# A change to a kernel

A Trainium2 kernel in raw Bass. Each change is traced through the code before it is run; then its result is given, and at the end why.

## The inputs

The reference program's inputs, by name, type and shape:

~~~text
x: float32 [1250, 1024]
src: int32 [20000]
dst: int32 [20000]
edge_weight: float32 [20000]
L0_gnn_qmask: float32 [50, 60, 2]
L0_gnn_W1: float32 [1024, 512]
L0_gnn_b1: float32 [512]
L0_gnn_gate_w: float32 [4, 1024, 1]
L0_gnn_gate_b: float32 [4, 1]
L1_gnn_bias: float32 [1024]
L2_gnn_W: float32 [1024, 1024]
L2_gnn_b: float32 [1024]
L3_gnn_W: float32 [1024, 1024]
L3_gnn_a: float32 [1, 2048]
~~~

## The kernel

This version passes the check below. Parts that the changes do not touch are left out, as marked.

~~~python
from contextlib import ExitStack
import concourse.bass as bass
from concourse import mybir
ALU = mybir.AluOpType
ACT = mybir.ActivationFunctionType
AX_X = mybir.AxisListType.X
F32 = mybir.dt.float32
F32R = mybir.dt.float32r
BF16 = mybir.dt.bfloat16
F16 = mybir.dt.float16
I32 = mybir.dt.int32
I16 = mybir.dt.int16
P = 128
D = 1024
HID = 512
GATES = 4
N = 1250
E = 20000
T = -(-N // P)
NP = T * P
KT = D // P
WT_TILES = KT
WIN = 32
QW = P // WIN
WINDOWS = T * QW
CHUNKS = 5
CAP = CHUNKS * P
EP = 125
EC = E // EP
GENERAL_CHUNKS = E // (EP * CHUNKS)
HALF = NP // 2
HT = T // 2
BANK = 512
GRP = 2
GROUPS = T // GRP
GC = GRP * P
SLOTS = 5
TANH_LEAD = 3
AL_FIRST = T - 2
EARLY = 2
DG = 8
SEL_PARTS = 5
LN_STEPS = 7
EPS_LN = 1e-5
EPS_GAT = 1e-5
SLOPE = 0.1
LOGIT_FLOOR = -887.2
KIB = 1024
def build_program(nc, x, src, dst, edge_weight, w1, b1, gate_w, gate_b, bias1, w2, b2, w3, att, out):
# ... lines 50 to 52 left out
    R_Y = base
    R_W = R_Y + 80 * KIB
    R_C = R_W + 64 * KIB
    R_X = R_C + T * NP * 2
    R_S = R_X + 32 * KIB
    places = [R_S]
    def at(name, shape, dtype, offset):
        return nc.alloc_sbuf_tensor_at(name, shape, dtype, offset=offset)
    def small(name, shape, dtype):
        size = 4 if dtype in (F32, F32R, I32) else 2
        for n in shape[1:]:
            size *= n
        offset = places[0]
        places[0] = -(-(offset + size) // 32) * 32
        assert places[0] <= limit, name
        return at(name, shape, dtype, offset)
    def sem(name):
        return ctx.enter_context(nc.semaphore(name))
    def sems(name, n):
        return [sem(f"{name}{i}") for i in range(n)]
    ps = ctx.enter_context(nc.psum_tensor("ps", [P, 8 * BANK], F32))
    x1_dram = nc.dram_tensor("x_after_0", (NP, D), F32).ap()
    x2_dram = nc.dram_tensor("x_after_1", (NP, D), F32).ap()
    x3_dram = nc.dram_tensor("x_after_2", (NP, D), F32).ap()
    count_dram = nc.dram_tensor("count_rows", (NP, NP), I16).ap()
    wt_dram = nc.dram_tensor("weight_rows", (NP, D), F32).ap()
# ... lines 79 to 97 left out
    PIECE = HALF * 4
# ... lines 99 to 110 left out
    top = at("top", [P, GC], F32R, R_X + 24 * KIB + SLOTS * GC * 4)
    low = at("low", [P, GC], F32R, R_X + 25 * KIB + SLOTS * GC * 4)
    slot = [R_X + 16 * KIB + 2 * KIB * s if s < 4 else R_Y + 2 * KIB * s for s in range(T)]
    att_e = [at(f"att_e{s}", [P, GC], F32, slot[s]) for s in range(T)]
    att_lo = [at(f"att_lo{s}", [P, GC], F32R, slot[s]) for s in range(T)]
    att_hi = [at(f"att_hi{s}", [P, GC], F32R, slot[s] + KIB) for s in range(T)]
    al_all = at("al_all", [P, NP], F32, R_X)
    e_part = at("e_part", [P, GC], F32, R_X + 5 * KIB)
    e_sum = at("e_sum", [P, GC], F32, R_X + 6 * KIB)
    gat_sums = [at(f"gat_sums{j}", [P, D], F32, R_Y + (32 + 4 * j) * KIB) for j in range(GRP)]
    elu_neg = [at(f"elu_neg{j}", [P, D], F32, R_Y + (40 + 4 * j) * KIB) for j in range(GRP)]
    countT = at("countT", [P, T, NP], I16, R_C)
    count = at("count", [P, T, NP], I16, R_C)
    o = [R_W]
    def build(name, shape, dtype):
        size = 4 if dtype in (F32, I32) else 2
        for n in shape[1:]:
            size *= n
        offset = o[0]
        o[0] += -(-size // 32) * 32
        assert o[0] <= R_C, name
        return at(name, shape, dtype, offset)
    onehot = [[build(f"onehot{c}_{j}", [P, NP], BF16) for j in range(QW)] for c in range(2)]
    onehot += [[at(f"onehot{c}_{j}", [P, NP], BF16, R_Y + 20 * KIB + ((c - 2) * QW + j) * NP * 2) for j in range(QW)]
               for c in range(2, CHUNKS)]
    sel = [build(f"sel{b}", [P, 4, QW * CHUNKS, WIN], BF16) for b in range(2)]
    iota_f = build("iota_f", [P, NP], F32)
    iota_h = build("iota_h", [P, NP], F16)
    count_f = [build(f"count_f{b}", [P, NP], F32) for b in range(2)]
    count_row = [build(f"count_row{b}", [P, NP], I16) for b in range(2)]
    weight_row = [build(f"weight_row{b}", [P, D], F32) for b in range(2)]
    ends_raw = [build(f"ends_raw{b}", [P, 2, QW * CHUNKS], I32) for b in range(2)]
    ends = [build(f"ends{b}", [P, 2, QW * CHUNKS], F32) for b in range(2)]
    ew = [build(f"ew{b}", [P, QW * CHUNKS], F32) for b in range(2)]
    ew_rest = [build(f"ew_rest{b}", [P, 2, QW * CHUNKS], F32) for b in range(2)]
    ew_part = [build(f"ew_part{b}", [P, 3, QW * CHUNKS], BF16) for b in range(2)]
    dst_raw = at("dst_raw", [P, EC], I32, R_W + 60 * KIB)
    dst_h = at("dst_h", [P, EC], F16, R_W + 61 * KIB)
    below = at("below", [P, EC, WINDOWS], BF16, R_W + 40 * KIB)
    ident = small("ident", [P, P], F32)
    ones = small("ones", [P, P], F32)
    zeros = small("zeros", [P, P], BF16)
    stats = [small(f"stats{b}", [P, 2, 6], F32) for b in range(2)]
    mv = [small(f"mv{b}", [P, 2], F32) for b in range(2)]
    ln = [small(f"ln{b}", [P, 6], F32) for b in range(2)]
# ... lines 156 to 162 left out
    firsts = small("firsts", [P, WINDOWS], F16)
    starts = small("starts", [P, WINDOWS], I32)
    captured = small("captured", [P, 1], F32)
    complete = small("complete", [P, 1], I32)
    gb = small("gb", [P, GATES], F32)
    u = small("u", [P, T], F32)
# ... lines 169 to 178 left out
    dst_ready = sem("dst_ready")
    consts_done = sem("consts_done")
    xin_landed = sems("xin_landed", 2)
    ln_chain = sem("ln_chain")
# ... lines 183 to 198 left out
        def __init__(self, n):
            self.n = n
        def pairs(self, i):
            return HT * self.n + i
        def tiles(self, t):
            return T * self.n + t
# ... lines 205 to 221 left out
    countT_ready = sem("countT_ready")
    count_row_ready = sem("count_row_ready")
    count_stored = sems("count_stored", 2)
    weights_stored = sems("weights_stored", 2)
# ... lines 226 to 302 left out
    NHALF = [1, 2, 2, 2]
    W_RAW = [w1_raw, wt_raw, w_raw, w_raw]
    W_HI = [w1_hi, wt_hi, w_hi, w_hi]
    W_LO = [w1_lo, wt_lo, w_lo, w_lo]
    TRANSPOSED = ps[:, 6 * BANK:8 * BANK]
    PRODUCTS = [ps[:, (2 + 2 * b) * BANK:(4 + 2 * b) * BANK] for b in range(2)]
    PRODUCT = [PRODUCTS, PRODUCTS, PRODUCTS, PRODUCTS[::-1]]
    def rows(t):
        return bass.ds(t * P, P)
    def split_act(act, d, ks):
        for k in ks:
            if k % 2 == 0:
                act.wait_ge(w_landed[k // 2], 16 * (d.n + 1))
            nc.scalar.activation(W_HI[d.n][:, k, :], W_RAW[d.n][:, k, :], ACT.Copy).then_inc(w_hi_ready, 1)
    def split_dve(dve, d, ks):
        for k in ks:
            dve.wait_ge(w_hi_ready, KT * d.n + k + 1)
            nc.vector.tensor_tensor(W_LO[d.n][:, k, :], W_RAW[d.n][:, k, :], W_HI[d.n][:, k, :].bitcast(F32),
                                    ALU.subtract).then_inc(w_lo_ready, 1)
    def stats_dve(dve, d, i, b):
        t = 2 * i + b
        dve.wait_ge(xin_landed[b], 16 * d.pairs(i + 1))
        for half in range(2):
            nc.vector.bn_stats(stats[b][:, half, :], xin[b][:, half * 512:(half + 1) * 512]).then_inc(ln_chain, 1)
        settled(dve, ln_chain, LN_STEPS * d.tiles(t) + 2)
        nc.vector.bn_aggr(mv[b][:, :], stats[b][:, :, :].rearrange("p a s -> p (a s)")).then_inc(ln_chain, 1)
        dve.wait_ge(ln_chain, LN_STEPS * d.tiles(t) + 3)
        nc.vector.tensor_scalar(ln[b][:, 0:1], mv[b][:, 1:2], EPS_LN, None, ALU.add).then_inc(var_ready, 1)
# ... lines 331 to 343 left out
    def root_act(act, d, i, b):
        act.wait_ge(var_ready, d.tiles(2 * i + b + 1))
        nc.scalar.activation(ln[b][:, 1:2], ln[b][:, 0:1], ACT.Sqrt).then_inc(root_ready, 1)
    def h_act(act, d, i, b):
        act.wait_ge(scale_ready, d.tiles(2 * i + b + 1))
        nc.scalar.activation(xin[b][:, :], xin[b][:, :], ACT.Relu, bias=ln[b][:, 3:4],
                             scale=ln[b][:, 5:6]).then_inc(h_ready, 1)
    def transposed_act(act, d, i, b):
        t = 2 * i + b
        act.wait_ge(h_transposed[b], d.pairs(i + 1))
        nc.scalar.activation(hT_hi[b][:, :, :].rearrange("p k m -> p (k m)"), TRANSPOSED,
                             ACT.Copy).then_inc(hT_hi_ready, 1)
    def transposed_dve(dve, d, i, b):
        t = 2 * i + b
        dve.wait_ge(hT_hi_ready, d.tiles(t + 1))
        nc.vector.tensor_tensor(hT_lo[b][:, :, :].rearrange("p k m -> p (k m)"), TRANSPOSED,
                                hT_hi[b][:, :, :].rearrange("p k m -> p (k m)").bitcast(F32),
                                ALU.subtract).then_inc(hT_lo_ready, 1)
    def transpose_pe(pe, d, i, b):
        t = 2 * i + b
        pe.wait_ge(h_ready, d.tiles(t + 1))
        pe.wait_ge(hT_lo_ready, d.tiles(t))
        for k in range(KT):
            last = nc.tensor.transpose(TRANSPOSED[:, k * P:(k + 1) * P], xin[b][:, k * P:(k + 1) * P], ident[:, :])
        last.then_inc(h_transposed[b], 1)
# ... lines 369 to 414 left out
        def two_tiles(i, behind=(None, None)):
            for b in range(2):
                stats_dve(dve, d, i + 1, b)
                transposed_dve(dve, d, i + b, 1 - b)
                scale_dve(dve, d, i + 1, b)
                finish(i, b)
                if behind[b] is not None:
                    behind[b]()
# ... lines 423 to 475 left out
    def load_weights(eng, d, dram):
        for q in range(4):
            eng.dma_start(W_RAW[d.n][:, 2 * q:2 * q + 2, :],
                          dram[2 * q * P:(2 * q + 2) * P, :].rearrange("(k p) n -> p k n", p=P)
                          ).then_inc(w_landed[q], 16)
    def settled(eng, semaphore, value):
        eng.wait_ge(semaphore, value)
        eng.sem_inc(settles, 1)
    @block.sync
    def _(sp):
# ... lines 486 to 496 left out
        def load_edges(i, b):
            for j in range(QW):
                start = sp.value_load(starts[0:1, bass.ds(QW * (2 * i + b) + j, 1)], min_val=0, max_val=E - CAP)
                cols = slice(j * CHUNKS, (j + 1) * CHUNKS)
                for to, of in ((ends_raw[b][:, 0, cols], src), (ends_raw[b][:, 1, cols], dst), (ew[b][:, cols], edge_weight)):
                    sp.dma_start(to, of[bass.ds(start, CAP)].rearrange("(p c) -> p c", c=CHUNKS)).then_inc(ends_landed[b], 16)
# ... lines 503 to 519 left out
        with sp.If(whole == 0):
            sp.sem_inc(gen_stored, 1)
            with sp.Fori(0, T) as a:
# ... lines 523 to 528 left out
                settled(sp, gen_row_ready, a + 1)
                sp.dma_start(count_dram[rows(a), :], count_row[0][:, :]).then_inc(gen_stored, 16)
                sp.dma_start(wt_dram[rows(a), :], weight_row[0][:, :]).then_inc(gen_stored, 16)
                settled(sp, gen_stored, 32 * (a + 1) + 1)
# ... lines 533 to 542 left out
        def load_x1(i):
            for b in range(2):
                settled(sp, half_stored[b], 16 * (i + 1))
                if not isinstance(i, int) or i > 0:
                    settled(sp, h_transposed[b], d.pairs(i))
                sp.dma_start(xin[b][:, :], x1_dram[rows(2 * i + b), :]).then_inc(xin_landed[b], 16)
# ... lines 549 to 569 left out
        def load_x3(i):
            for b in range(2):
                settled(sp, agg_stored[b], 16 * (i + 1))
                settled(sp, h_transposed[b], d.pairs(i))
                sp.dma_start(xin[b][:, :], x3_dram[rows(2 * i + b), :]).then_inc(xin_landed[b], 16)
        def load_count(i):
            sp.dma_start(count[:, bass.ds(2 * i, 2), :], count_dram[bass.ds(2 * i * P, 2 * P), :].rearrange("(t p) s -> p t s", p=P)
                         ).then_inc(count_landed, 16)
# ... lines 578 to 586 left out
        def load3(i, b):
            sp.dma_start(xres[b][:, :], x3_dram[rows(2 * i + b), :]).then_inc(gat_landed[b], 16)
        def store3(i, b):
            settled(sp, gat_added, 2 * i + b + 1)
            sp.dma_start(out[rows(2 * i + b), :], xres[b][:, :]).then_inc(gat_stored[b], 16)
            settled(sp, gat_stored[b], 16 * (i + 1))
# ... lines 593 to 598 left out
                load3(i + 1, b)
        store3(HT - 1, 0)
        for half in range(2):
            sp.wait_ge(gat_added, T + half)
            cols = slice(half * HID, (half + 1) * HID)
            sp.dma_start(out[(T - 1) * P:N, cols], xres[1][0:N - (T - 1) * P, cols]).then_inc(gat_stored[1], 16)
        sp.wait_ge(gat_stored[1], 16 * (HT + 1))
    @block.gpsimd
    def _(pool):
        nc.gpsimd.memset(ones[:, :], 1.0).then_inc(consts_done, 1)
        nc.gpsimd.memset(zeros[:, :], 0.0).then_inc(consts_done, 1)
        pool.wait_ge(consts_done, 1)
        nc.gpsimd.affine_select(out=ident[:, :], in_=ones[:, :], pattern=[[-1, P]], compare_op=ALU.is_equal, fill=0.0,
                                base=0, channel_multiplier=1).then_inc(consts_done, 1)
        nc.gpsimd.memset(ones_h[:, :], 1.0).then_inc(consts_done, 1)
        nc.gpsimd.iota(firsts[:, :], [[WIN, WINDOWS]], base=0, channel_multiplier=0,
                       allow_small_or_imprecise_dtypes=True).then_inc(firsts_done, 1)
        pool.wait_ge(dst_landed, 16)
        nc.gpsimd.tensor_copy(dst_h[0:EP, :], dst_raw[0:EP, :]).then_inc(dst_ready, 1)
        nc.gpsimd.iota(iota_f[:, :], [[1, NP]], base=0, channel_multiplier=0,
                       allow_small_or_imprecise_dtypes=True).then_inc(iota_done, 1)
        pool.wait_ge(iota_done, 1)
        nc.gpsimd.tensor_copy(iota_h[:, :], iota_f[:, :]).then_inc(iota_done, 1)
        d = dense[0]
        def first_half(i, b, n):
            if not isinstance(i, int) or i > 0:
                settled(pool, stored[b], 16 * d.pairs(i))
            pool.dma_start(xres[b][0:n, 0:HID], x[bass.ds((2 * i + b) * P, n), 0:HID]).then_inc(res_landed[b], 16)
            settled(pool, res_landed[b], 16 * d.pairs(i + 1))
            settled(pool, product_read[b], d.pairs(i + 1))
            nc.gpsimd.tensor_tensor(xres[b][:, 0:HID], xres[b][:, 0:HID], g[:, bass.ds(2 * i + b, 1), :].rearrange("p a n -> p (a n)"),
                                    ALU.add).then_inc(res_added, 1)
            settled(pool, res_added, d.tiles(2 * i + b + 1))
            pool.dma_start(x1_dram[rows(2 * i + b), 0:HID], xres[b][:, 0:HID]).then_inc(stored[b], 16)
# ... lines 633 to 637 left out
        def weight_parts(i, b):
# ... lines 639 to 641 left out
            whole, rest, part = ew[b], ew_rest[b], ew_part[b]
            nc.gpsimd.tensor_copy(part[:, 0, :], whole[:, :]).then_inc(parts_chain, 1)
            settled(pool, parts_chain, SEL_PARTS * a + 1)
            nc.gpsimd.tensor_tensor(rest[:, 0, :], whole[:, :], part[:, 0, :], ALU.subtract).then_inc(parts_chain, 1)
            settled(pool, parts_chain, SEL_PARTS * a + 2)
            nc.gpsimd.tensor_copy(part[:, 1, :], rest[:, 0, :]).then_inc(parts_chain, 1)
            settled(pool, parts_chain, SEL_PARTS * a + 3)
            nc.gpsimd.tensor_tensor(rest[:, 1, :], rest[:, 0, :], part[:, 1, :], ALU.subtract).then_inc(parts_chain, 1)
            settled(pool, parts_chain, SEL_PARTS * a + 4)
            nc.gpsimd.tensor_copy(part[:, 2, :], rest[:, 1, :]).then_inc(parts_chain, 1)
            settled(pool, parts_chain, SEL_PARTS * a + 5)
            for k in range(3):
                last = nc.gpsimd.tensor_tensor(sel[b][:, 1 + k, :, :], sel[b][:, 0, :, :],
                                               part[:, k, :].unsqueeze(2).to_broadcast([P, QW * CHUNKS, WIN]), ALU.mult)
            last.then_inc(wsel_ready, 1)
        weight_parts(0, 0)
        first_half(HT - 1, 0, P)
        def store_rows(i, b, weights):
            a = 2 * i + b
            settled(pool, counts_copied, a + 1)
            if not isinstance(i, int) or i > 0:
                settled(pool, count_stored[b], 16 * i)
            nc.gpsimd.tensor_copy(count_row[b][:, :], count_f[b][:, :]).then_inc(count_row_ready, 1)
            settled(pool, count_row_ready, a + 1)
            pool.dma_start(count_dram[rows(a), :], count_row[b][:, :]).then_inc(count_stored[b], 16)
            if weights:
                settled(pool, weights_copied, a + 1)
                pool.dma_start(wt_dram[rows(a), :], weight_row[b][:, :]).then_inc(weights_stored[b], 16)
        weight_parts(0, 1)
        store_rows(0, 0, True)
        weight_parts(1, 0)
        store_rows(0, 1, True)
        with pool.Fori(1, WT_TILES // 2 - 1) as i:
            weight_parts(i, 1)
            store_rows(i, 0, True)
            weight_parts(i + 1, 0)
            store_rows(i, 1, True)
        weight_parts(WT_TILES // 2 - 1, 1)
# ... lines 680 to 686 left out
        with pool.If(whole == 0):
            for b in range(2):
                pool.wait_ge(count_stored[b], 16 * HT)
            with pool.Fori(0, T) as a:
                settled(pool, gen_copied, 2 * (a + 1) + 1)
                nc.gpsimd.tensor_copy(count_row[0][:, :], count_f[0][:, :]).then_inc(gen_row_ready, 1)
        pool.sem_inc(built, 1)
        half = [xres[c % 2][:, c // 2 * HID:(c // 2 + 1) * HID] for c in range(4)]
        def load_half(t):
            n = min(P, N - t * P)
            pool.dma_start(half[t % 4][0:n, :], x[t * P:t * P + n, HID:D]).then_inc(half_landed[t % 4], 16)
# ... lines 698 to 701 left out
        for t in range(T):
            pool.wait_ge(half_landed[t % 4], 16 * (t // 4 + 1))
            pool.wait_ge(sum_read, T * (GATES - 1) + t + 1)
            nc.gpsimd.tensor_tensor(half[t % 4], half[t % 4], g[:, t, :], ALU.add).then_inc(half_added, 1)
            pool.wait_ge(half_added, t + 1)
            pool.dma_start(x1_dram[t * P:(t + 1) * P, HID:D], half[t % 4]).then_inc(half_stored[t % 2], 16)
# ... lines 708 to 711 left out
        def load1(i, b):
            pool.dma_start(xres[b][:, :], x1_dram[rows(2 * i + b), :]).then_inc(res_landed[b], 16)
        def store1(i, b):
            t = 2 * i + b
            settled(pool, product_read[b], d.pairs(i + 1))
            nc.gpsimd.tensor_tensor(xres[b][:, :], xres[b][:, :], row_all[:, :], ALU.add).then_inc(res_added, 1)
            settled(pool, res_added, d.tiles(t + 1))
            pool.dma_start(x2_dram[rows(t), :], xres[b][:, :]).then_inc(stored[b], 16)
            settled(pool, stored[b], 16 * d.pairs(i + 1))
# ... lines 721 to 730 left out
        def load2(i, b):
            pool.dma_start(xres[b][:, :], x2_dram[rows(2 * i + b), :]).then_inc(agg_landed[b], 16)
        def store2(i, b):
            settled(pool, agg_read, 2 * GRP + 2 * i + b + 1)
            pool.dma_start(x3_dram[rows(2 * i + b), :], xres[b][:, :]).then_inc(agg_stored[b], 16)
            settled(pool, agg_stored[b], 16 * (i + 1))
# ... lines 737 to 745 left out
        def sum_e(grp, s, first):
            n = T * grp + s
            settled(pool, att_e_ready, n + 1)
            if not first or s > 0:
                settled(pool, e_summed, n)
            if s == 0:
                nc.gpsimd.tensor_copy(e_part[:, :], att_e[s][:, :]).then_inc(e_summed, 1)
            elif s < T - 1:
                nc.gpsimd.tensor_tensor(e_part[:, :], e_part[:, :], att_e[s][:, :], ALU.add).then_inc(e_summed, 1)
            else:
                if not first:
                    settled(pool, gat_ready, GRP * grp)
                nc.gpsimd.tensor_tensor(e_sum[:, :], e_part[:, :], att_e[s][:, :], ALU.add).then_inc(e_summed, 1)
        for s in range(T):
            sum_e(0, s, True)
        with pool.Fori(1, GROUPS) as grp:
            for s in range(T):
                sum_e(grp, s, False)
    COUNTS = ps[:, 0:NP]
    WEIGHTS = ps[:, 3 * BANK:3 * BANK + D]
    COUNT_T = ps[:, 5 * BANK:5 * BANK + NP]
    BLOCKS = [(0, BANK), (BANK, 2 * BANK), (2 * BANK, NP)]
    SUMS = [ps[:, k * BANK:(k + 1) * BANK] for k in range(HT)]
    U_ALL = ps[:, HT * BANK:HT * BANK + HALF]
    AGG2 = [[ps[:, (4 * c + 2 * j) * BANK:(4 * c + 2 * j + 2) * BANK] for j in range(GRP)] for c in range(2)]
    AGG = [ps[:, 4 * j * BANK:(4 * j + 2) * BANK] for j in range(GRP)]
    DEN = [ps[:, (2 + j) * BANK:(2 + j) * BANK + 2] for j in range(GRP)]
    @block.scalar
    def _(act):
        dense_act(act, dense[0], lambda i, b: None)
        def take_rows(i, b, weights):
            a = 2 * i + b
            act.wait_ge(count_transposed[b], i)
            act.wait_ge(count_row_ready, 2 * i)
            if weights:
                act.wait_ge(counts_ready, a + 1)
            else:
                act.wait_ge(onehot_used[CHUNKS - 1], a + 1)
            nc.scalar.activation(count_f[b][:, :], COUNTS, ACT.Copy,
                                 accum_out=deg[:, bass.ds(a, 1)]).then_inc(counts_copied, 1)
            if weights:
                act.wait_ge(onehot_used[CHUNKS - 1], a + 1)
                act.wait_ge(weights_stored[b], 16 * i)
                nc.scalar.activation(weight_row[b][:, :], WEIGHTS, ACT.Copy).then_inc(weights_copied, 1)
            act.wait_ge(count_transposed[b], i + 1)
            nc.scalar.activation(countT[:, :, bass.ds(a * P, P)], COUNT_T.rearrange("p (s n) -> p s n", n=P),
                                 ACT.Copy).then_inc(countT_ready, 1)
        take_rows(0, 0, True)
        take_rows(0, 1, True)
        with act.Fori(1, WT_TILES // 2) as i:
            take_rows(i, 0, True)
            take_rows(i, 1, True)
        take_rows(HT - 1, 0, False)
        take_rows(HT - 1, 1, False)
        act.wait_ge(complete_ready, 1)
        whole = act.value_load(complete[0:1, 0:1], min_val=0, max_val=1)
        with act.If(whole == 0):
            act.wait_ge(count_row_ready, T)
            for b in range(2):
                act.wait_ge(weights_stored[b], 16 * WT_TILES // 2)
            act.sem_inc(gen_copied, 1)
            act.sem_inc(gen_countT_ready, 1)
            with act.Fori(0, T) as a:
                act.wait_ge(gen_summed, a + 1)
                act.wait_ge(gen_stored, 32 * a + 1)
                nc.scalar.activation(count_f[0][:, :], COUNTS, ACT.Copy,
                                     accum_out=deg[:, bass.ds(a, 1)]).then_inc(gen_copied, 1)
                nc.scalar.activation(weight_row[0][:, :], WEIGHTS, ACT.Copy).then_inc(gen_copied, 1)
                act.wait_ge(gen_transposed, a + 1)
                nc.scalar.activation(countT[:, :, bass.ds(a * P, P)], COUNT_T.rearrange("p (s n) -> p s n", n=P),
                                     ACT.Copy).then_inc(gen_countT_ready, 1)
            act.wait_ge(gen_countT_ready, T + 1)
        act.sem_inc(built, 1)
# ... lines 819 to 821 left out
        def g_split(t):
            nc.scalar.activation(g_hi[:, t, :], g[:, t, :], ACT.Identity,
                                 scale=dis[:, 0, t:t + 1]).then_inc(g_hi_ready, 1)
        def tanh(q, r, h, s):
            k = s % SLOTS
            act.wait_ge(mask_used[k], 2 * q + s // SLOTS)
            if s == 0:
                act.wait_ge(u_spread, q + 1)
            if h == 0:
                act.wait_ge(gates_ready, T * r + s + 1)
            nc.scalar.activation(mask[k][:, :], U_ALL, ACT.Tanh, bias=v[:, s:s + 1]).then_inc(tanh_ready, 1)
        def mask_hi_of(q, s):
            k = s % SLOTS
            act.wait_ge(mask_ready, T * q + s + 1)
            nc.scalar.activation(mask_hi[k][:, :], mask[k][:, :], ACT.Copy).then_inc(mask_hi_ready, 1)
        def half_act(q, r, h, split, last=False):
            for s in range(T):
# ... lines 839 to 884 left out
        def y_act(d, i, b):
            t = 2 * i + b
            act.wait_ge(product_ready[b], d.pairs(i + 1))
            if d.n == 2:
                nc.scalar.activation(y_all[:, bass.ds(t, 1), 0, :].rearrange("p a n -> p (a n)"), PRODUCT[d.n][b], ACT.Identity,
                                     scale=dis[:, 1, bass.ds(t, 1)]).then_inc(y_hi_ready, 1)
            else:
                nc.scalar.activation(y_all[:, bass.ds(t, 1), 0, :].rearrange("p a n -> p (a n)"), PRODUCT[d.n][b],
                                     ACT.Copy).then_inc(y_hi_ready, 1)
        def counts_act(grp, s, ring=cnt2):
            act.wait_ge(cnt_used[s % SLOTS], 2 * grp + s // SLOTS)
            nc.scalar.activation(ring[s % SLOTS][:, :], countT[:, s, bass.ds(grp * GC, GC)],
                                 ACT.Copy).then_inc(cnt_ready, 1)
        def first_counts():
            act.wait_ge(h_transposed[1], dense[2].pairs(HT))
            act.wait_ge(loops_added, T)
            for s in range(SLOTS):
                counts_act(0, s)
# ... lines 903 to 917 left out
        def exps(grp, s):
            act.wait_ge(leaky_ready, T * grp + s + 1)
            nc.scalar.activation(att_e[s][:, :], att_e[s][:, :], ACT.Exp, scale=-1.0).then_inc(exp_ready, 1)
        def att_hi_of(grp, s):
            act.wait_ge(att_e_ready, T * grp + s + 1)
            nc.scalar.activation(att_hi[s][:, :], att_e[s][:, :], ACT.Copy).then_inc(att_hi_ready, 1)
        ALL = slice(0, D)
        def gat_take(m, j, cols=ALL, first=True):
            act.wait_ge(gat_ready, m + 1)
            if first:
                nc.scalar.activation(rden[:, j, 0:1], DEN[j][:, 0:1], ACT.Copy).then_inc(den_taken, 1)
            nc.scalar.activation(gat_sums[j][:, cols], AGG[j][:, cols], ACT.Copy).then_inc(gat_read, 1)
        def elu_act(m, j, cols=ALL):
            act.wait_ge(gat_neg_ready, m + 1)
            nc.scalar.activation(elu_neg[j][:, cols], elu_neg[j][:, cols], ACT.Exp).then_inc(gat_exp_ready, 1)
            nc.scalar.activation(gat_sums[j][:, cols], gat_sums[j][:, cols], ACT.Relu,
                                 scale=rden[:, j, 1:2]).then_inc(gat_pos_ready, 1)
        def attention_act(grp, steps, first, last):
            for s in steps:
# ... lines 937 to 941 left out
                if first and s == HT + 2:
                    act.wait_ge(al_spread, 2)
                    nc.scalar.activation(al_all[:, AL_FIRST * P:NP], TRANSPOSED[:, 0:NP - AL_FIRST * P],
                                         ACT.Copy).then_inc(al_all_ready, 1)
                if not first and s == 2:
                    for j in range(GRP):
# ... lines 948 to 950 left out
        def attention_start():
            act.wait_ge(al_spread, 1)
            nc.scalar.activation(al_all[:, 0:AL_FIRST * P], TRANSPOSED, ACT.Copy).then_inc(al_all_ready, 1)
            exps(0, 0)
            attention_act(0, range(EARLY), True, False)
        dense_act(act, dense[3], lambda i, b: y_act(dense[3], i, b), late=attention_start)
        attention_act(0, range(EARLY, T), True, False)
        with act.Fori(1, GROUPS - 1) as grp:
            attention_act(grp, range(T), False, False)
        attention_act(GROUPS - 1, range(T), False, True)
        gat_take(T - 2, 0)
        elu_act(T - 2, 0)
        for half in range(2):
            cols = slice(half * HID, (half + 1) * HID)
            gat_take(T - 1 + half, 1, cols, half == 0)
            elu_act(T - 1 + half, 1, cols)
    @block.vector
    def _(dve):
        dve.wait_ge(consts_done, 4)
        d0 = dense[0]
        def x1(i, b):
            if isinstance(i, int) and i == HT - 1 and b == 0:
                dve.wait_ge(iota_done, 2)
                select(0, 0)
            dve.wait_ge(consts_landed, 32)
            dve.wait_ge(product_ready[b], d0.pairs(i + 1))
            nc.vector.tensor_tensor(g[:, bass.ds(2 * i + b, 1), :].rearrange("p a n -> p (a n)"), PRODUCT[0][b][:, 0:HID],
                                    b1_all[:, :], ALU.add).then_inc(product_read[b], 1)
        def select(i, b):
            a = 2 * i + b
            dve.wait_ge(ends_landed[b], 16 * 3 * QW * (i + 1))
            if not isinstance(i, int) or i > 0:
                dve.wait_ge(onehot_used[CHUNKS - 1], a - 1)
            nc.vector.tensor_copy(ends[b][:, :, :], ends_raw[b][:, :, :]).then_inc(ends_ready, 1)
            dve.wait_ge(ends_ready, a + 1)
            nc.vector.tensor_tensor(
                sel[b][:, 0, :, :].rearrange("p (j c) i -> p j c i", c=CHUNKS),
                ends[b][:, 1, :].rearrange("p (j c) -> p j c", c=CHUNKS).unsqueeze(3).to_broadcast([P, QW, CHUNKS, WIN]),
                iota_f[:, bass.ds(a * P, P)].rearrange("p (j i) -> p j i", i=WIN).unsqueeze(2).to_broadcast([P, QW, CHUNKS, WIN]),
                ALU.is_equal).then_inc(sel_ready, 1)
        def onehots(i, b, nxt, chunks=range(CHUNKS), behind=None):
            for c in chunks:
                dve.wait_ge(onehot_used[c], 2 * i + b)
                for j in range(QW):
                    last = nc.vector.tensor_scalar(onehot[c][j][:, :], iota_h[:, :], ends[b][:, 0, j * CHUNKS + c:j * CHUNKS + c + 1],
                                                   None, ALU.is_equal)
                last.then_inc(onehot_ready, 1)
                if behind is not None:
                    behind(c)
                if c == CHUNKS - 1 and nxt is not None:
                    select(*nxt)
        def edges_below(quarter):
            n = EC // 4
            cols = slice(quarter * n, (quarter + 1) * n)
            dve.wait_ge(firsts_done, 1)
            dve.wait_ge(dst_ready, 1)
            nc.vector.tensor_tensor(below[0:EP, cols, :], dst_h[0:EP, cols].unsqueeze(2).to_broadcast([EP, n, WINDOWS]),
                                    firsts[0:EP, :].unsqueeze(1).to_broadcast([EP, n, WINDOWS]),
                                    ALU.is_lt).then_inc(below_ready, 1)
        def window_starts():
            dve.wait_ge(below_summed, 1)
            nc.vector.tensor_reduce(below_n[0:1, :], ps[0:1, 0:DG * WINDOWS].rearrange("p (c w) -> p w c", w=WINDOWS), AX_X,
                                    ALU.add).then_inc(below_chain, 1)
            dve.wait_ge(below_chain, 1)
            nc.vector.tensor_scalar(starts[0:1, :], below_n[0:1, :], float(E - CAP), None, ALU.min).then_inc(starts_ready, 1)
        def first_selections():
            onehots(0, 0, None, range(2))
# ... lines 1018 to 1023 left out
        def gates(t, count):
            if not isinstance(count, int) or count > 0:
                dve.wait_ge(gates_ready, count)
            nc.vector.tensor_tensor_reduce(gate_scratch[:, :], g[:, t, :], gw[:, 0:HID], 1.0, 0.0, ALU.mult, ALU.add,
                                           u[:, t:t + 1]).then_inc(u_ready, 1)
            dve.wait_ge(u_ready, count + 1)
            nc.vector.tensor_tensor_reduce(gate_scratch[:, :], g[:, t, :], gw[:, HID:2 * HID], 1.0, gb_col[:, 0:1], ALU.mult, ALU.add,
                                           v[:, t:t + 1]).then_inc(gates_ready, 1)
        def g_rest(t, done):
            dve.wait_ge(g_hi_ready, done + 1)
            nc.vector.scalar_tensor_tensor(g_lo[:, t, :], g[:, t, :], dis[:, 0, t:t + 1], g_hi[:, t, :].bitcast(F32),
                                           ALU.mult, ALU.subtract).then_inc(g_lo_ready, 1)
# ... lines 1036 to 1044 left out
        dve.wait_ge(captured_summed, 1)
        nc.vector.tensor_scalar(complete[:, :], ps[:, 0:1], float(E), None, ALU.is_equal).then_inc(complete_ready, 1)
        dve.wait_ge(complete_ready, 1)
        whole = dve.value_load(complete[0:1, 0:1], min_val=0, max_val=1)
        with dve.If(whole == 0):
            dsel = sel[0][:, :, :, :].rearrange("p k a i -> p k (a i)").rearrange("p k (c m) -> p k c m", m=P)
            STEPS = 8
# ... lines 1052 to 1098 left out
        def mask_of(q, h, s):
            k = s % SLOTS
            dve.wait_ge(tanh_ready, T * q + s + 1)
            nc.vector.tensor_tensor(mask[k][:, :], mask[k][:, :], countT[:, s, h * HALF:(h + 1) * HALF], ALU.mult).then_inc(mask_ready, 1)
        def mask_rest(q, s):
            k = s % SLOTS
            dve.wait_ge(mask_hi_ready, T * q + s + 1)
            nc.vector.tensor_tensor(mask_lo[k][:, :], mask[k][:, :], mask_hi[k][:, :].bitcast(F32), ALU.subtract).then_inc(mask_lo_ready, 1)
        def take_sums(q, h):
            for dd in range(HT):
                t = HT * h + dd
                if dd < HT - 1:
                    dve.wait_ge(sum_ready, (HT - 1) * q + dd + 1)
                else:
                    dve.wait_ge(mask_used[SLOTS - 1], 2 * q + 2)
                nc.vector.scalar_tensor_tensor(g[:, t, :], SUMS[dd], dis[:, 0, t:t + 1], g[:, t, :],
                                               ALU.mult, ALU.add).then_inc(sum_read, 1)
        def half_dve(q, h, nxt, last=False):
# ... lines 1117 to 1171 left out
        def residual(i, b):
            dve.wait_ge(res_landed[b], 16 * d1.pairs(i + 1))
            dve.wait_ge(product_ready[b], d1.pairs(i + 1))
            nc.vector.tensor_tensor(xres[b][:, :], PRODUCT[1][b], xres[b][:, :], ALU.add).then_inc(product_read[b], 1)
        dense_dve(dve, d1, residual, dense[2])
        d2 = dense[2]
        def y_rest(i, b):
            t = 2 * i + b
            dve.wait_ge(y_hi_ready, t + 1)
            nc.vector.scalar_tensor_tensor(y_all[:, bass.ds(t, 1), 1, :].rearrange("p a n -> p (a n)"), PRODUCT[2][b], dis[:, 1, bass.ds(t, 1)],
                                           y_all[:, bass.ds(t, 1), 0, :].rearrange("p a n -> p (a n)").bitcast(F32),
                                           ALU.mult, ALU.subtract).then_inc(product_read[b], 1)
        def self_loops():
            for t in range(T):
                nc.vector.tensor_tensor(countT[:, t, t * P:(t + 1) * P], countT[:, t, t * P:(t + 1) * P], ident[:, :],
                                        ALU.add).then_inc(loops_added, 1)
        dense_dve(dve, d2, y_rest, late=self_loops)
        def gcn_out(grp, j):
            t = GRP * grp + j
            sums = AGG2[grp % 2][j]
            if j == 0:
                dve.wait_ge(agg_ready, grp + 1)
            else:
                dve.wait_ge(cnt_used[SLOTS - 1], 2 * grp + 2)
            nc.vector.scalar_tensor_tensor(sums, sums, dis[:, 1, t:t + 1], row_all[:, :], ALU.mult, ALU.add).then_inc(agg_chain, 1)
            dve.wait_ge(agg_chain, t + 1)
            dve.wait_ge(agg_landed[j], 16 * (grp + 1))
            nc.vector.scalar_tensor_tensor(xres[j][:, :], sums, 0.0, xres[j][:, :], ALU.max, ALU.add).then_inc(agg_read, 1)
        def low_counts(grp):
            with dve.If(whole == 0):
                with dve.Fori(0, T) as s:
                    dve.wait_ge(low_used, T * grp + s + 1)
                    nc.vector.tensor_copy(top[:, :], countT[:, bass.ds(s, 1), grp * GC:(grp + 1) * GC].rearrange("p a n -> p (a n)")
                                          ).then_inc(low_chain, 1)
                    dve.wait_ge(low_chain, T * grp + s + 1)
                    nc.vector.tensor_tensor(low[:, :], countT[:, bass.ds(s, 1), grp * GC:(grp + 1) * GC].rearrange("p a n -> p (a n)"),
                                            top[:, :].bitcast(F32), ALU.subtract).then_inc(low_ready, 1)
# ... lines 1209 to 1238 left out
        def logits(grp, s):
            if not isinstance(grp, int) or grp > 0:
                dve.wait_ge(att_used, T * (grp - 1) + s + 1)
            nc.vector.tensor_scalar(att_e[s][:, :], al_all[:, bass.ds(grp * GC, GC)], ar[:, s:s + 1], LOGIT_FLOOR, ALU.add, ALU.max).then_inc(logit_ready, 1)
            dve.wait_ge(logit_ready, T * grp + s + 1)
            nc.vector.scalar_tensor_tensor(att_e[s][:, :], att_e[s][:, :], SLOPE, att_e[s][:, :], ALU.mult, ALU.max).then_inc(leaky_ready, 1)
        def att_of(grp, s):
            dve.wait_ge(exp_ready, T * grp + s + 1)
            nc.vector.tensor_tensor(att_e[s][:, :], att_e[s][:, :], count[:, s, bass.ds(grp * GC, GC)], ALU.mult).then_inc(att_e_ready, 1)
        def att_rest(grp, s):
            dve.wait_ge(att_hi_ready, T * grp + s + 1)
            dve.wait_ge(e_summed, T * grp + s + 1)
            nc.vector.tensor_tensor(att_lo[s][:, :], att_e[s][:, :], att_hi[s][:, :].bitcast(F32), ALU.subtract).then_inc(att_lo_ready, 1)
        GAT_STEPS = 2
        ALL = slice(0, D)
        def elu_start(m, j, cols=ALL, first=True):
            if first:
                dve.wait_ge(den_taken, m + 1)
                nc.vector.tensor_scalar(rden[:, j, 0:1], rden[:, j, 0:1], EPS_GAT, None, ALU.add).then_inc(gat_chain, 1)
                dve.wait_ge(gat_chain, GAT_STEPS * m + 1)
                nc.vector.reciprocal(rden[:, j, 1:2], rden[:, j, 0:1]).then_inc(gat_chain, 1)
                dve.wait_ge(gat_chain, GAT_STEPS * m + 2)
            dve.wait_ge(gat_read, m + 1)
            nc.vector.tensor_scalar(elu_neg[j][:, cols], gat_sums[j][:, cols], rden[:, j, 1:2], 0.0, ALU.mult, ALU.min
                                    ).then_inc(gat_neg_ready, 1)
        def elu_end(m, grp, j, cols=ALL):
            dve.wait_ge(gat_landed[j], 16 * (grp + 1))
            dve.wait_ge(gat_exp_ready, m + 1)
            nc.vector.scalar_tensor_tensor(elu_neg[j][:, cols], elu_neg[j][:, cols], -1.0, xres[j][:, cols], ALU.add, ALU.add
                                           ).then_inc(elu_added, 1)
            dve.wait_ge(elu_added, m + 1)
            dve.wait_ge(gat_pos_ready, m + 1)
            nc.vector.tensor_tensor(xres[j][:, cols], elu_neg[j][:, cols], gat_sums[j][:, cols], ALU.add).then_inc(gat_added, 1)
# ... lines 1272 to 1289 left out
        def attention_start():
            dve.wait_ge(al_ready, AL_FIRST)
            dve.wait_ge(count_landed, 16 * HT)
            dve.wait_ge(al_all_ready, 1)
            logits(0, 0)
            logits(0, 1)
            att_of(0, 0)
            attention_dve(0, range(EARLY), True, False)
        dense_dve(dve, d3, scores, late=attention_start)
        dve.wait_ge(al_ready, T)
        attention_dve(0, range(EARLY, T), True, False)
        with dve.Fori(1, GROUPS - 1) as grp:
            attention_dve(grp, range(T), False, False)
        attention_dve(GROUPS - 1, range(T), False, True)
        elu_start(T - 2, 0)
        elu_end(T - 2, GROUPS - 1, 0)
        for half in range(2):
            cols = slice(half * HID, (half + 1) * HID)
            elu_start(T - 1 + half, 1, cols, half == 0)
            elu_end(T - 1 + half, GROUPS - 1, 1, cols)
    @block.tensor
    def _(pe):
        pe.wait_ge(consts_done, 4)
        def sum_below():
            pe.wait_ge(below_ready, 4)
            for c in range(0, EC, DG):
                last = nc.tensor.matmul(ps[0:1, 0:DG * WINDOWS], ones_h[0:EP, 0:1], below[0:EP, c:c + DG, :].rearrange("p c w -> p (c w)"),
                                        start=(c == 0), stop=(c == EC - DG))
            last.then_inc(below_summed, 1)
        dense_pe(pe, dense[0], aside=sum_below)
        for b in range(2):
            pe.wait_ge(product_read[b], dense[0].pairs(HT))
        def rows_pe(i, b, weights):
            a = 2 * i + b
            pe.wait_ge(wsel_ready if weights else sel_ready, a + 1)
            pe.wait_ge(counts_copied, a)
            for c in range(CHUNKS):
                pe.wait_ge(onehot_ready, CHUNKS * a + c + 1)
                for lo, hi in BLOCKS:
                    for j in range(QW):
                        last = nc.tensor.matmul(COUNTS[j * WIN:(j + 1) * WIN, lo:hi], sel[b][:, 0, j * CHUNKS + c, :],
                                                onehot[c][j][:, lo:hi], start=(c == 0), stop=(c == CHUNKS - 1))
                if weights:
                    if c == CHUNKS - 1:
                        last.then_inc(counts_ready, 1)
                    if c == 0:
                        pe.wait_ge(weights_copied, a)
                    for lo, hi in BLOCKS[:2]:
                        for k in range(3):
                            for j in range(QW):
                                last = nc.tensor.matmul(WEIGHTS[j * WIN:(j + 1) * WIN, lo:hi], sel[b][:, 1 + k, j * CHUNKS + c, :],
                                                        onehot[c][j][:, lo:hi], start=(c == 0 and k == 0),
                                                        stop=(c == CHUNKS - 1 and k == 2))
                last.then_inc(onehot_used[c], 1)
            pe.wait_ge(counts_copied, a + 1)
            pe.wait_ge(countT_ready, a)
            for s in range(T):
                last = nc.tensor.transpose(COUNT_T[:, s * P:(s + 1) * P], count_f[b][:, s * P:(s + 1) * P], ident[:, :])
            last.then_inc(count_transposed[b], 1)
        rows_pe(0, 0, True)
        rows_pe(0, 1, True)
        with pe.Fori(1, WT_TILES // 2) as i:
            rows_pe(i, 0, True)
            rows_pe(i, 1, True)
        rows_pe(HT - 1, 0, False)
        rows_pe(HT - 1, 1, False)
        pe.wait_ge(captured_ready, 1)
        nc.tensor.matmul(ps[:, 0:1], ones[:, :], captured[:, :], start=True, stop=True).then_inc(captured_summed, 1)
        pe.wait_ge(complete_ready, 1)
        whole = pe.value_load(complete[0:1, 0:1], min_val=0, max_val=1)
        with pe.If(whole == 0):
            pe.sem_inc(gen_used, 1)
            dsel = sel[0][:, :, :, :].rearrange("p k a i -> p k (a i)").rearrange("p k (c m) -> p k c m", m=P)
            with pe.Fori(0, T) as a:
                pe.wait_ge(gen_copied, 2 * a + 1)
                for part, blocks in ((COUNTS, BLOCKS), (WEIGHTS, BLOCKS[:2])):
                    for lo, hi in blocks:
                        nc.tensor.matmul(part[:, lo:hi], zeros[:, :], iota_h[:, lo:hi], start=True, stop=False, skip_group_check=True)
                with pe.Fori(0, GENERAL_CHUNKS) as c:
                    n = a * GENERAL_CHUNKS + c
                    pe.wait_ge(gen_ready, n + 1)
                    for q in range(CHUNKS):
                        right = onehot[q // QW][q % QW]
                        for lo, hi in BLOCKS:
                            last = nc.tensor.matmul(COUNTS[:, lo:hi], dsel[0:EP, 0, q, :], right[0:EP, lo:hi], start=False, stop=False, skip_group_check=True)
                        for lo, hi in BLOCKS[:2]:
                            for k in range(3):
                                last = nc.tensor.matmul(WEIGHTS[:, lo:hi], dsel[0:EP, 1 + k, q, :], right[0:EP, lo:hi], start=False, stop=False, skip_group_check=True)
                    last.then_inc(gen_used, 1)
                for part, blocks in ((COUNTS, BLOCKS), (WEIGHTS, BLOCKS[:2])):
                    for lo, hi in blocks:
                        last = nc.tensor.matmul(part[:, lo:hi], zeros[:, :], iota_h[:, lo:hi], start=False, stop=True, skip_group_check=True)
                last.then_inc(gen_summed, 1)
                pe.wait_ge(gen_copied, 2 * a + 2)
                pe.wait_ge(gen_countT_ready, a + 1)
                for s in range(T):
                    last = nc.tensor.transpose(COUNT_T[:, s * P:(s + 1) * P], count_f[0][:, s * P:(s + 1) * P], ident[:, :])
                last.then_inc(gen_transposed, 1)
            pe.wait_ge(gen_copied, 2 * T + 1)
            pe.wait_ge(gen_countT_ready, T + 1)
        pe.sem_inc(built, 1)
        def is_first(q):
            return isinstance(q, int) and q == 0
        def is_last(q):
            return isinstance(q, int) and q == 2 * GATES - 1
        def spread_u(q, h):
            pe.wait_ge(u_ready, HT * q + HT)
            pe.wait_ge(tanh_ready, 2 * HT * q)
            for dd in range(HT):
                last = nc.tensor.matmul(U_ALL[:, dd * P:(dd + 1) * P], u[:, h * HT + dd:h * HT + dd + 1].to_broadcast([P, P]), ident[:, :],
                                        start=True, stop=True)
            last.then_inc(u_spread, 1)
        def half_pe(q, r, h):
            for s in range(T):
# ... lines 1404 to 1412 left out
                for dd in range(HT):
                    if s == 0 and not is_first(q):
                        pe.wait_ge(sum_read, HT * q - HT + dd + 1)
                    cols = slice(dd * P, (dd + 1) * P)
                    nc.tensor.matmul(SUMS[dd], mask_hi[k][:, cols], g_hi[:, s, :], start=(s == 0), stop=False)
                    nc.tensor.matmul(SUMS[dd], mask_hi[k][:, cols], g_lo[:, s, :], start=False, stop=False)
                    last = nc.tensor.matmul(SUMS[dd], mask_lo[k][:, cols], g_hi[:, s, :], start=False, stop=(s == T - 1))
                    if s == T - 1 and dd < HT - 1:
                        last.then_inc(sum_ready, 1)
# ... lines 1422 to 1431 left out
        def low_pe(grp, sums):
            with pe.If(whole == 0):
                with pe.Fori(0, T) as s:
                    pe.wait_ge(low_ready, T * grp + s + 1)
                    for j in range(GRP):
                        for n in range(2):
                            for part in range(2):
                                last = nc.tensor.matmul(
                                    sums[j][:, n * BANK:(n + 1) * BANK], low[:, j * P:(j + 1) * P],
                                    y_all[:, bass.ds(s, 1), part, n * BANK:(n + 1) * BANK].rearrange("p a n -> p (a n)"),
                                    start=False, stop=False, skip_group_check=True)
                    last.then_inc(low_used, 1)
# ... lines 1444 to 1469 left out
        def spread_al(tiles):
            pe.wait_ge(al_copied, tiles[-1] + 1)
            for t in tiles:
                last = nc.tensor.matmul(TRANSPOSED[:, (t - tiles[0]) * P:(t - tiles[0] + 1) * P],
                                        al[:, t:t + 1].to_broadcast([P, P]), ident[:, :], start=True, stop=True)
            last.then_inc(al_spread, 1)
        dense_pe(pe, dense[3], free=lambda b: pe.wait_ge(agg_read, 2 * GRP + T - GRP * (1 - b)), late=lambda: spread_al(range(AL_FIRST)))
        def gat_step(s, j, ns):
            cols = slice(j * P, (j + 1) * P)
            for left, rights in ((att_hi[s][:, cols], (y_hi[s], y_lo[s])), (att_lo[s][:, cols], (y_hi[s],))):
                for n in ns:
                    for right in rights:
                        last = nc.tensor.matmul(AGG[j][:, n * BANK:(n + 1) * BANK], left, right[:, n * BANK:(n + 1) * BANK],
                                                start=(s == 0 and len(rights) == 2 and right is y_hi[s]),
                                                stop=(s == T - 1 and len(rights) == 1))
            return last
        def row_sums(j):
            return nc.tensor.matmul(DEN[j], e_sum[:, j * P:(j + 1) * P], ones[:, 0:2], start=True, stop=True)
# ... lines 1488 to 1518 left out
_INS = ["x", "src", "dst", "edge_weight", "L0_gnn_W1", "L0_gnn_b1", "L0_gnn_gate_w", "L0_gnn_gate_b", "L1_gnn_bias",
        "L2_gnn_W", "L2_gnn_b", "L3_gnn_W", "L3_gnn_a"]
def kernel(**inputs):
# ... lines 1522 to 1526 left out
    for name in _INS:
        a = np.ascontiguousarray(inputs[name])
        arrays[f"in_{name}"] = a
        args.append(nc.dram_tensor(f"in_{name}", a.shape, mybir.dt.from_np(a.dtype), kind="ExternalInput").ap())
    out = nc.dram_tensor("out_x", (N, D), F32, kind="ExternalOutput").ap()
# ... lines 1532 to 1535 left out
~~~

## The check

Each version is built for the chip and then run in the instruction-level simulator with its race detector on. The run must end, and the outputs must be finite and agree with the reference within bounds. A version can fail by a data race, a semaphore race, a deadlock, NaN or inf, wrong values, a read of memory that it has not written, or a refusal by the build. The simulator fills memory that was never written with NaN and refuses most reads of bytes that still belong to an earlier tile. The race detector takes semaphore waits and drains, with what follows from them, as order. Queue order serves between TensorE's matmuls and transposes, except in the row-tile case below; on another engine it does not order a compute instruction's write after an earlier compute instruction's read, whatever the distance. It also counts as data races, when nothing orders them, two engines on one PSUM bank and 32-partition quadrant, reads included; two matmuls from different row tiles of one tiling mode into one bank and quadrant; and two Pool instructions in which different Q7 cores both read or both write the same 16 partitions, the cores being counted from each operand's start partition. A wait on an engine's compute instruction covers its earlier compute instructions. Most reads of SBUF or PSUM bytes last written under another tensor's name are refused, padding included.

## Change 1, to the kernel above

~~~diff
--- before.py
+++ after.py
@@ -130,6 +130,7 @@
         o[0] += -(-size // 32) * 32
         assert o[0] <= R_C, name
         return at(name, shape, dtype, offset)
+    ident_r = build("ident_r", [P, P], F32R)
     onehot = [[build(f"onehot{c}_{j}", [P, NP], BF16) for j in range(QW)] for c in range(2)]
     onehot += [[at(f"onehot{c}_{j}", [P, NP], BF16, R_Y + 20 * KIB + ((c - 2) * QW + j) * NP * 2) for j in range(QW)]
                for c in range(2, CHUNKS)]
@@ -137,6 +138,7 @@
     iota_f = build("iota_f", [P, NP], F32)
     iota_h = build("iota_h", [P, NP], F16)
     count_f = [build(f"count_f{b}", [P, NP], F32) for b in range(2)]
+    count_r = [nc.alloc_sbuf_tensor_at(f"count_r{b}", [P, NP], F32R, offset=o[0] + (b - 2) * NP * 4) for b in range(2)]
     count_row = [build(f"count_row{b}", [P, NP], I16) for b in range(2)]
     weight_row = [build(f"weight_row{b}", [P, D], F32) for b in range(2)]
     ends_raw = [build(f"ends_raw{b}", [P, 2, QW * CHUNKS], I32) for b in range(2)]
@@ -611,6 +613,8 @@
         nc.gpsimd.affine_select(out=ident[:, :], in_=ones[:, :], pattern=[[-1, P]], compare_op=ALU.is_equal, fill=0.0,
                                 base=0, channel_multiplier=1).then_inc(consts_done, 1)
         nc.gpsimd.memset(ones_h[:, :], 1.0).then_inc(consts_done, 1)
+        pool.wait_ge(consts_done, 3)
+        nc.gpsimd.tensor_copy(ident_r[:, :], ident[:, :]).then_inc(consts_done, 1)
         nc.gpsimd.iota(firsts[:, :], [[WIN, WINDOWS]], base=0, channel_multiplier=0,
                        allow_small_or_imprecise_dtypes=True).then_inc(firsts_done, 1)
         pool.wait_ge(dst_landed, 16)
@@ -661,7 +665,7 @@
             settled(pool, counts_copied, a + 1)
             if not isinstance(i, int) or i > 0:
                 settled(pool, count_stored[b], 16 * i)
-            nc.gpsimd.tensor_copy(count_row[b][:, :], count_f[b][:, :]).then_inc(count_row_ready, 1)
+            nc.gpsimd.tensor_copy(count_row[b][:, :], count_r[b][:, :].bitcast(F32)).then_inc(count_row_ready, 1)
             settled(pool, count_row_ready, a + 1)
             pool.dma_start(count_dram[rows(a), :], count_row[b][:, :]).then_inc(count_stored[b], 16)
             if weights:
@@ -763,6 +767,7 @@
                 sum_e(grp, s, False)
     COUNTS = ps[:, 0:NP]
     WEIGHTS = ps[:, 3 * BANK:3 * BANK + D]
+    COUNT_T_R = ps[:, 5 * BANK:5 * BANK + NP].bitcast(F32R)
     COUNT_T = ps[:, 5 * BANK:5 * BANK + NP]
     BLOCKS = [(0, BANK), (BANK, 2 * BANK), (2 * BANK, NP)]
     SUMS = [ps[:, k * BANK:(k + 1) * BANK] for k in range(HT)]
@@ -781,7 +786,7 @@
                 act.wait_ge(counts_ready, a + 1)
             else:
                 act.wait_ge(onehot_used[CHUNKS - 1], a + 1)
-            nc.scalar.activation(count_f[b][:, :], COUNTS, ACT.Copy,
+            nc.scalar.activation(count_r[b][:, :], COUNTS, ACT.Copy,
                                  accum_out=deg[:, bass.ds(a, 1)]).then_inc(counts_copied, 1)
             if weights:
                 act.wait_ge(onehot_used[CHUNKS - 1], a + 1)
@@ -966,7 +971,7 @@
             elu_act(T - 1 + half, 1, cols)
     @block.vector
     def _(dve):
-        dve.wait_ge(consts_done, 4)
+        dve.wait_ge(consts_done, 5)
         d0 = dense[0]
         def x1(i, b):
             if isinstance(i, int) and i == HT - 1 and b == 0:
@@ -1309,7 +1314,7 @@
             elu_end(T - 1 + half, GROUPS - 1, 1, cols)
     @block.tensor
     def _(pe):
-        pe.wait_ge(consts_done, 4)
+        pe.wait_ge(consts_done, 5)
         def sum_below():
             pe.wait_ge(below_ready, 4)
             for c in range(0, EC, DG):
@@ -1344,7 +1349,7 @@
             pe.wait_ge(counts_copied, a + 1)
             pe.wait_ge(countT_ready, a)
             for s in range(T):
-                last = nc.tensor.transpose(COUNT_T[:, s * P:(s + 1) * P], count_f[b][:, s * P:(s + 1) * P], ident[:, :])
+                last = nc.tensor.transpose(COUNT_T_R[:, s * P:(s + 1) * P], count_r[b][:, s * P:(s + 1) * P], ident_r[:, :])
             last.then_inc(count_transposed[b], 1)
         rows_pe(0, 0, True)
         rows_pe(0, 1, True)
~~~

### Trace

1. The diff, hunk by hunk.
- `ident_r` ([P,P] F32R, 512 bytes per partition) becomes the first `build` tensor, so every later `build` tensor moves up 512 bytes.
- `count_r[b]` ([P,NP] F32R) is placed at `o[0] + (b - 2) * NP * 4`, taken just after `count_f`.
- Pool gains `wait_ge(consts_done, 3)` and a copy of `ident` into `ident_r`, with a fifth increment of `consts_done`.
- `store_rows` reads `count_r[b]` bitcast to F32.
- `COUNT_T_R` is an F32R view of `ps` from bank 5.
- `take_rows` on ScalarE writes `count_r[b]`.
- VectorE and TensorE wait for 5 instead of 4.
- The fast-path count transposes use `COUNT_T_R`, `count_r` and `ident_r`.

2. Build-region sum in bytes from R_W.
- `ident_r` 0–512. `onehot` is 8 × 2560, ending at 20992. `sel` is 2 × 5120, ending at 31232.
- `iota_f` ends at 36352, `iota_h` at 38912, `count_f` at 49152, `count_row` at 54272, `weight_row` at 62464.
- `ends_raw` is 2 × 160, ending at 62784; `ends` at 63104; `ew` is 2 × 96, ending at 63296; `ew_rest` at 63616; `ew_part` is 2 × 128, ending at 63872.
- The limit is 65536, so `assert o[0] <= R_C` holds with 1664 bytes to spare.

3. Does `count_r` sit exactly on `count_f`? At its definition `o[0]` is R_W + 49152, so b=0 starts at 38912 and b=1 at 44032. Both match `count_f`, and `count_row` starts at 49152, clear of them.

4. Are those shared bytes read under the wrong name? On the fast path the writer is `activation(count_r[b][:, :], COUNTS, ...)`, and both readers (Pool's `tensor_copy` and TensorE's transpose) name `count_r`. A bitcast keeps the tensor. In the general path ScalarE writes `count_f[0]` before Pool and TensorE read `count_f[0]`, behind `gen_copied`. Each phase writes the full [P,NP] before reading under the same name.

5. Fixed-offset neighbours that the shift meets.
- `below` is at 40960–53760 (160 × 40 × 2 = 12800 bytes). `iota_h` now ends at 38912, still below it. `count_r` overlaps it, as `count_f` did.
- `dst_raw` is at 61440–62080 and now lies wholly in `weight_row[1]`.
- `dst_h` is at 62464–62784 and now coincides with both `ends_raw` tensors.

6. Can an edge DMA into `ends_raw` land while VectorE still reads `dst_h`? `load_edges` takes its address from `starts`. `starts` is written after `dve.wait_ge(below_summed, 1)`; TensorE sums only after `pe.wait_ge(below_ready, 4)`, and those four increments come from the instructions that read `dst_h`. The SP wait before the first `load_edges` is left out. Reading valid starts requires that chain, and the old layout already had an `ew` DMA over the same `dst_h` bytes. Pool's write of `dst_h` precedes `dst_ready`, which heads the chain.

7. `weight_row[1]` and `count_r` over the early scratch. ScalarE writes `count_r` after `counts_ready`. TensorE reached those matmuls after `dense_pe`, which takes `sum_below` as its aside, so `below` has been read before program-order TensorE work increments `counts_ready`. `weight_row[1]` waits on `onehot_used[4]`, later still; Pool's read of `dst_raw` precedes `dst_ready`. Both orders rest on waits.

8. `ident_r` at R_W + 0–512 is written at kernel start, where of the `build` tensors only `onehot0_0` was before. Is another early tensor there? Of the printed R_W tensors, none covers it: `onehot0_0` starts at 512, and `below` and `dst_*` lie above 40 KiB. Lines 79 to 110, which place the weights and activations, are left out, so the early occupant cannot be established. `iota_f` was already written at start at byte 30720, and onehots 2 to 4 sit in R_Y from 20 KiB. Neither settles the first 512 bytes, which stay a risk rather than a finding.

9. The end of `ident_r`'s life. Its last read is the transpose of a = 9, before `captured_ready` and before `pe.sem_inc(built, 1)`. On the fast path `count_f` had the same last TensorE reader. Whoever refills R_W is left out; `built` is the printed signal, and it follows these transposes.

10. `consts_done`. Pool issues ones (1), zeros (2), ident (3), `ones_h` (4), then `wait_ge(3)`. Could zeros and `ones_h` satisfy it without ident? All increments are on Pool in queue order. The Trainium skill's GPSIMD page says each core starts the next instruction after its share and that completion needs all eight cores, so the increment of `ones_h` cannot precede the completion of ident; the check also lets a wait on an engine's compute instruction cover its earlier compute instructions. The copy keeps its partitions on the same cores. Its increment is the fifth, so `pe.wait_ge(consts_done, 5)` and the VectorE wait are both reachable. Pool's copy waits only on Pool, so there is no cycle.

11. Operands of the new transpose. `count_r` and `ident_r` are both F32R, and the output view is F32R. The PSUM page of the Trainium skill says transposes write the input dtype uncast, so matching output is required and present. The slices at 5 × 512 + s × 128 fill banks 5, 6 and half of 7; 128 divides 512, so none crosses a bank. ScalarE reads the same `ps` as F32. Both F32R inputs are written as F32R by ScalarE and Pool instructions. The skill does not say whether the builder takes an F32R write from Pool; a copy between 4-byte types in SBUF breaks no stated rule.

12. Values. `COUNTS` holds sums of 0/1 products, small integers, and `ident_r` holds 0 and 1, so any rounding to F32R leaves them unchanged. `accum_out=deg` is still F32. `count_row` receives integers, and `countT` is a cast of the transpose.

13. Waits around `count_r`.
- For a = 0 ScalarE needs `count_transposed[0]` ≥ 0 and `count_row_ready` ≥ 0.
- For a = 4 (i = 2, b = 0) it needs `count_transposed[0]` ≥ 2, reached after transposes a = 0 and 2, and `count_row_ready` ≥ 4, so the copy of a = 2 is done.
- For a = 9 it needs 4 and 8.
- TensorE waits `counts_copied` ≥ a + 1 before transposing and `countT_ready` ≥ a before overwriting `COUNT_T_R`.

No bank or buffer loses a guard.

14. Weighing: no printed line produces a fault. The riskiest new access is the early write of `ident_r` at R_W + 0, with the hidden early layout; the second is the build's view of F32R transposes. On the Pool-to-TensorE side, `pe.wait_ge(consts_done, 5)` closes the access. The forecast is that the changed kernel passes.

Verdict before the run: it passes the check (chance of passing: 77 in 100).

### Result

The version read memory that it had not written, or went out of bounds.

~~~text
RuntimeError: Attempt to read data for sbuf tensor ident_r_141 (id: 98) accessed memory that's potentially conflicting with
  - onehot0_0_142 (line 60, 
~~~

## Trying a fix

The message refuses a read of `ident_r_141` (id 98) because of `onehot0_0_142`; the text is cut inside the latter's entry, after `line 60`. `build` uses `size = 4 if dtype in (F32, I32) else 2`, so the new F32R tensor `ident_r` is charged 2 × 128 = 256 bytes, while it occupies 512. `onehot0_0` therefore starts at R_W + 256, over columns 64 to 127 of `ident_r`. Pool fills `ident_r` at the start, VectorE then writes `onehot0_0`, and the first count transpose reads `ident_r`. The added `build("ident_r", [P, P], F32R)` exposes the omission. A repair must reserve all 512 bytes. Correcting the size rule does so for every F32R tensor; `small` already lists F32R, and no other printed `build` call uses it.

~~~diff
--- before.py
+++ after.py
@@ -124,5 +124,5 @@
     o = [R_W]
     def build(name, shape, dtype):
-        size = 4 if dtype in (F32, I32) else 2
+        size = 4 if dtype in (F32, F32R, I32) else 2
         for n in shape[1:]:
             size *= n
~~~

`onehot0_0` now starts at R_W + 512, clear of `ident_r`. All later build tensors move up 256 bytes more and end at 63872 of 65536, so the assertion holds, and `count_r` follows `count_f` because both derive from `o[0]`. The edge DMAs over `dst_h` remain ordered through `starts`. The remaining risks are a left-out early tensor over the first 512 bytes and a race report that the refused read hid; neither looks likely. Chance of passing: 84 in 100.

The patched version passed the check.

The run confirms that charging F32R four bytes cures the fault; the patched version was not run on a chip. `ident_r` keeps its place and all 512 bytes, and no wait, copy or part of the change is given up; the cost is 256 more bytes of the build region. The forecast's "remain ordered through `starts`" rests partly on the left-out wait before the first `load_edges`. No other printed place needs the mend.

## Why change 1 failed

The rule that decides the case is the check's: most reads of bytes last written under another tensor's name are refused. Before the change no printed `build` call passed F32R, so the size line was right for each dtype that it met, and the tensors stood apart.

The overlap follows from the code. A chip would be harmed: the Trainium skill's TensorE page gives `out = in.T @ identity`, and half of this identity's columns would hold one-hot bits, so `countT` would be wrong (not run).

The trace in hindsight. Step 2 went wrong at "`ident_r` 0–512". It took four bytes per F32R element without running the printed size line of `build`. The contrast was printed too: `small` tests `(F32, F32R, I32)`.

In the failing version everything built after it moves up 256 bytes, not the 512 of step 1. `ew_part` ends at 63616, leaving 1920 bytes; the assert in step 2 holds with either size. In step 3 `o[0]` is R_W + 48896 and `count_r` starts at 38656, still matching `count_f`.

In step 5 `iota_h` ends at 38656, not 38912, still below `below`, and `dst_h` overlaps `ends_raw[1]` and then `ends`, not both `ends_raw`; both claims fit the patched version. Step 8's "`onehot0_0` starts at 512" is false and hid the collision while the step looked at early occupants. Step 12's "`ident_r` holds 0 and 1" fails at the transposes. Step 14's "no printed line produces a fault" is false: the printed size line of `build` produces it. Step 4 applied the name rule to `count_r` and `count_f` alone.

To carry over. When a change passes a dtype new to a hand-written allocator, run the allocator's own size expression for that dtype and compare the result with the bytes the tensor occupies and the offset of the next tensor.
